# A change to a kernel

A Trainium2 kernel in raw Bass. Each change is traced through the code before it is run; then its result is given, and at the end why.

## The inputs

From the reference program:

~~~python
kernel_name = 'mk_adj_resnorm_d2_adj_r2_be4c98'
~~~

The reference program's inputs, by name, type and shape:

~~~text
x: float32 [64, 128, 512]
adj: float32 [128, 128]
L0_gnn_bias: float32 [128]
L1_gnn_W_lang: float32 [512, 512]
L1_gnn_W_grav: float32 [512, 512]
L1_gnn_W_V: float32 [512, 512]
L1_gnn_W_O: float32 [512, 512]
L1_gnn_gate_logit: float32 []
L1_gnn_log_sigma: float32 []
~~~

## The kernel

This version passes the check below. Parts that the changes do not touch are left out, as marked.

~~~python
from contextlib import ExitStack
import concourse.bass as bass
from concourse import mybir
F32 = mybir.dt.float32
F16 = mybir.dt.float16
BF16 = mybir.dt.bfloat16
I32 = mybir.dt.int32
ALU = mybir.AluOpType
ACT = mybir.ActivationFunctionType
AX = mybir.AxisListType
ABSMAX = bass.bass_isa.ReduceOp.absmax
P = 128
EXPONENT = 0x7F800000
def wait(eng, sem, value):
    if not isinstance(value, int) or value > 0:
        eng.wait_ge(sem, value)
def build(nc, x, adj, bias, wlT, wgT, wv, woT, gate, log_sigma, out):
    B, L, NODES = x.shape
    assert L == P and NODES % P == 0
    KB = NODES // P
    GB = 4
    NG = B // GB
    K_NEAR = max(int(NODES * 0.3), 1)
    ROUNDS = K_NEAR // 8
    LAST = K_NEAR % 8
    CB = 4
    NC = B // CB
    LG = P // CB
    CL = L // LG
    SLOTS = 6
    assert NG % 2 == 0 and NG >= 4 and NC % 2 == 0 and NC > SLOTS + 2 and LAST > 0
    N4 = GB * P
    X_HAT = 2.0 ** 12
    S_SCALE = 1.0 / (X_HAT * X_HAT * B)
    X_UP, W_UP, A_UP, H_UP, K_UP = 2.0 ** 13, 2.0 ** 14, 2.0 ** 12, 2.0 ** 8, 2.0 ** 14
    XW_DOWN, Z_DOWN, VO_DOWN, V_DOWN = 2.0 ** -17, 2.0 ** -16, 2.0 ** -22, 2.0 ** -16
    ALPHA = 1.0 / (X_UP * W_UP * XW_DOWN * A_UP)
    Z_UNIT = 1.0 / (H_UP * W_UP * Z_DOWN)
    BETA = 1.0 / (H_UP * W_UP * W_UP * VO_DOWN * W_UP * V_DOWN * K_UP)
    TAKEN, SELF, PAD = -1e30, -2e30, -3e30
    NORM_EPS, LN_EPS, ROW_EPS = 1e-12, 1e-5, 1e-8
    x_chunk = x.rearrange("(c b) (g l) n -> c (b g) l n", b=CB, g=LG)
    x_group = x.rearrange("(g b) l n -> g l b n", b=GB)
    out_group = out.rearrange("(g b) l n -> g l b n", b=GB)
    with ExitStack() as ctx:
        def sb(name, shape, dt=F32):
            return ctx.enter_context(nc.sbuf_tensor(name, shape, dt))
        def sem(name):
            return ctx.enter_context(nc.semaphore(name))
        bank = [ctx.enter_context(nc.psum_tensor(f"bank{i}", [P, 512], F32)) for i in range(8)]
# ... lines 51 to 55 left out
        PARTS = 3
# ... lines 57 to 81 left out
        up = sb("up", [P, 8])
        col = sb("col", [P, 16])
        D_MAX, D_POW, D_INV, ALPHA_C, CAP_C, KAPPA, W_L, W_G, BETA_C, T0, T1, HK = range(12)
        c1 = lambda i: col[:, i:i + 1]
        deg_m, deg_t, deg_u, dinv, dinv_col = (sb(n, [P, KB]) for n in ("deg_m", "deg_t", "deg_u", "dinv", "dinv_col"))
        top8 = sb("top8", [P, KB, 8])
        stats = sb("stats", [P, GB, 6])
        stats2 = sb("stats2", [P, GB, 6])
        mv = sb("mv", [P, GB, 2])
# ... lines 91 to 95 left out
        KIB = 1024
        arena = sb("arena", [P, 198 * KIB // 4])
        def at(start, free, dt=F32):
            size = (2 if dt == F16 else 4)
            n = 1
            for d in free:
                n *= d
            flat = arena[:, start // 4:(start + n * size) // 4]
            if dt == F16:
                flat = flat.bitcast(F16)
            if len(free) == 1:
                return flat
            names = "abcd"[:len(free)]
            spec = f"p ({' '.join(names)}) -> p {' '.join(names)}"
            return flat.rearrange(spec, **dict(zip(names, free)))
        TILES = B * L // P
# ... lines 112 to 115 left out
        S = at(176 * KIB, [KB, NODES])
        work = at(184 * KIB, [KB, NODES + 8])
        ssum = [at((193 + 2 * i) * KIB - KIB // 2, [NODES]) for i in range(2)]
        wT_h = [at((128 + 8 * i) * KIB, [KB, NODES], F16) for i in range(3)]
        wT_l = [at((132 + 8 * i) * KIB, [KB, NODES], F16) for i in range(3)]
        an_h = at(152 * KIB, [KB, NODES], F16)
        an_l = at(156 * KIB, [KB, NODES], F16)
        w_raw = [at(160 * KIB, [KB, NODES]), at(168 * KIB, [KB, NODES]),
                 at(88 * KIB, [KB, NODES]), at(96 * KIB, [KB, NODES])]
        A = work[:, :, 0:NODES]
        squares = at(120 * KIB, [KB, NODES])
        vo_h = [at(104 * KIB, [KB, NODES], F16), at(112 * KIB, [KB, NODES], F16)]
        vo_l = [at(108 * KIB, [KB, NODES], F16), at(116 * KIB, [KB, NODES], F16)]
        vo_raw = at(120 * KIB, [KB, NODES])
        vo_squares = at(80 * KIB, [KB, NODES])
        dinv_rep = at(168 * KIB, [KB, P])
        cross = rinv_rep
        xg = at(0, [GB, NODES])
        x_h = at(8 * KIB, [GB, NODES], F16)
        x_l = at(12 * KIB, [GB, NODES], F16)
        xw_h = at(16 * KIB, [GB, KB, P], F16)
# ... lines 137 to 150 left out
        kT_l = at(109 * KIB, [GB, P], F16)
        names = """consts_made picks_made const_steps small_in bias_in
            sq_ready ssum_ready nrm_ps nrm_in nrm_ready rinv_made rinv_ready spread_ps xn_ready xn_h_ready xn_l_ready gram_ps cross_out gram_full
            S_ready S_turned work_ready work_filled work_23_ready pick_steps A_ready stream_done
            w_in0 w_in1 w_in2 w_in3 magn_ready magn_x magn_all_ready magn_guarded magn_root scale_steps scale_ready
            adj_h_ready adj_l_ready w_scaled vo_out vo_magn_ready vo_magn_all vo_guarded vo_root vo_steps vo_up w_h_ready w_l_ready vo_ps vo_scaled
            deg_ps deg_steps deg_in deg_root dinv_ready dinv_ps d_ready an_h_ready an_l_ready an_f
# ... lines 158 to 167 left out
        def three(pe, dst, ah, al, bh, bl, start, stop):
            pe.matmul(dst, ah, bh, start=start, stop=False)
            pe.matmul(dst, ah, bl, start=False, stop=False)
            return pe.matmul(dst, al, bh, start=False, stop=stop)
        def h_rows(g, b):
            return s[("h_01_ready", "h_23_ready")[b // (GB // 2)]], g * (GB // 2) + (b % (GB // 2) + 1)
        def per_item(c):
            return c.unsqueeze(2).broadcast_to([P, GB, P])
        def for_items(m):
            return m.unsqueeze(1).broadcast_to([P, GB, P])
        block = ctx.enter_context(nc.Block())
        @block.sync
        def _(sp):
# ... lines 181 to 184 left out
            sp.dma_start(gate_c[:], gate.broadcast_to([P, 1])).then_inc(s["small_in"], 16)
            sp.dma_start(ls_c[:], log_sigma.broadcast_to([P, 1])).then_inc(s["small_in"], 16)
            for c in range(SLOTS, NC):
                sp.wait_ge(s["xn_l_ready"], c - SLOTS + 1)
                sp.dma_start(xc[c % SLOTS], x_chunk[c]).then_inc(x_loaded[c % SLOTS], 16)
            sp.wait_ge(s["ssum_ready"], NC)
            sp.dma_start(w_raw[0], wlT.rearrange("(k p) e -> p k e", p=P)).then_inc(s["w_in0"], 16)
            sp.dma_start(w_raw[1], wgT.rearrange("(k p) e -> p k e", p=P)).then_inc(s["w_in1"], 16)
            sp.wait_ge(s["gram_ps"], 4)
            sp.dma_start(w_raw[2], wv.rearrange("(k p) e -> p k e", p=P)).then_inc(s["w_in2"], 16)
            sp.dma_start(w_raw[3], woT.rearrange("(k p) e -> p k e", p=P)).then_inc(s["w_in3"], 16)
            sp.dma_start(xg, x_group[0]).then_inc(s["x_in"], 16)
            def load_x(g):
                sp.wait_ge(s["y_ready"], g * GB)
                sp.wait_ge(s["x_h_ready"], g)
                sp.wait_ge(s["x_l_ready"], g)
                sp.dma_start(xg, x_group[g]).then_inc(s["x_in"], 16)
            def store(g):
                sp.wait_ge(s["o_ready"], g * GB + GB)
                sp.dma_start(out_group[g], y2).then_inc(s["stored"], 16)
            load_x(1)
# ... lines 206 to 216 left out
        def _(pool):
# ... lines 218 to 226 left out
            pool.affine_select(out=ident[:], in_=ident[:], compare_op=ALU.not_equal, fill=1.0, base=0,
                               pattern=[[-1, P]], channel_multiplier=1).then_inc(s["consts_made"], 1)
            pool.affine_select(out=self_mark[:], in_=self_mark[:], compare_op=ALU.not_equal, fill=SELF, base=0,
                               pattern=[[-1, P]], channel_multiplier=1).then_inc(s["consts_made"], 1)
            pool.affine_select(out=item_of[:], in_=item_of[:], compare_op=ALU.is_ge, fill=0.0, base=0,
                               pattern=[[-LG, CB]], channel_multiplier=1).then_inc(cs, 1)
            pool.wait_ge(cs, 8)
            pool.affine_select(out=item_of[:], in_=item_of[:], compare_op=ALU.is_ge, fill=0.0, base=LG - 1,
                               pattern=[[LG, CB]], channel_multiplier=-1).then_inc(s["consts_made"], 1)
            pool.affine_select(out=pick_item[:], in_=pick_item[:], compare_op=ALU.is_ge, fill=0.0, base=0,
                               pattern=[[-PARTS, GB], [0, P]], channel_multiplier=1).then_inc(cs, 1)
            pool.wait_ge(cs, 9)
            pool.affine_select(out=pick_item[:], in_=pick_item[:], compare_op=ALU.is_ge, fill=0.0, base=PARTS - 1,
# ... lines 240 to 243 left out
            pool.affine_select(out=mask[:], in_=adj_sb[:], compare_op=ALU.not_equal, fill=0.0, base=0,
                               pattern=[[-1, P]], channel_multiplier=1).then_inc(s["consts_made"], 1)
            for c in range(NC):
                pool.wait_ge(s["xn_h_ready"], c + 1)
                o = slice(c * CL, (c + 1) * CL)
                pool.tensor_tensor(xn_l[:, o, :], xc[c % SLOTS], xn_h[:, o, :],
                                   ALU.subtract).then_inc(s["xn_l_ready"], 1)
            for i in range(KB // 2, KB):
                pool.wait_ge(s["work_filled"], i - KB // 2 + 1)
                pool.tensor_tensor(work[:, i, i * P:(i + 1) * P], work[:, i, i * P:(i + 1) * P], self_mark[:],
                                   ALU.add).then_inc(s["work_23_ready"], 1)
            pool.wait_ge(s["magn_ready"], 5)
            pool.wait_ge(s["magn_x"], 1)
            pool.partition_all_reduce(magn_all[:], magn[:], P, ABSMAX).then_inc(s["magn_all_ready"], 1)
            pool.wait_ge(s["magn_all_ready"], 1)
            pool.tensor_scalar(magn_all[:], magn_all[:], 1e-30, None, ALU.max).then_inc(s["magn_guarded"], 1)
            pool.wait_ge(s["adj_h_ready"], 2)
            pool.tensor_tensor(adj_l[:], adj_sb[:], adj_h[:], ALU.subtract).then_inc(s["adj_l_ready"], 1)
            pool.wait_ge(s["x_h_ready"], 1)
            pool.tensor_tensor(x_l, y, x_h, ALU.subtract).then_inc(s["x_l_ready"], 1)
            for i, (raw, hi, lo) in enumerate([(w_raw[0], wT_h[0], wT_l[0]), (w_raw[1], wT_h[1], wT_l[1]),
                                               (w_raw[2], vo_h[0], vo_l[0]), (w_raw[3], vo_h[1], vo_l[1])]):
                pool.wait_ge(s["w_h_ready"], i + 1)
                pool.tensor_tensor(lo, raw, hi, ALU.subtract).then_inc(s["w_l_ready"], 1)
            pool.wait_ge(s["vo_magn_ready"], 1)
            pool.partition_all_reduce(vo_magn[:, 1:2], vo_magn[:, 0:1], P, ABSMAX).then_inc(s["vo_magn_all"], 1)
            pool.wait_ge(s["vo_magn_all"], 1)
            pool.tensor_scalar(vo_magn[:, 1:2], vo_magn[:, 1:2], 1e-30, None, ALU.max).then_inc(s["vo_guarded"], 1)
            pool.wait_ge(s["w_h_ready"], 5)
            pool.tensor_tensor(wT_l[2], vo_raw, wT_h[2], ALU.subtract).then_inc(s["w_l_ready"], 1)
            def part(g, src, parts, used, steps, done):
                wait(pool, used, g)
# ... lines 276 to 295 left out
        def _(pe):
# ... lines 297 to 312 left out
            def cross_product(r, xh, xl, start, stop):
                mine = slice(r * P, (r + 1) * P)
                pe.matmul(cross_ps[r], xh[:, mine], xl[:, mine], start=start, stop=stop, skip_group_check=True)
# ... lines 316 to 336 left out
            def finish_diagonal(r):
                pe.wait_ge(s["cross_out"], r + 1)
                pe.matmul(bank[r][:, 0:P], ident[:], cross[:, r, :], start=False, stop=False, skip_group_check=True)
                pe.matmul(bank[r][:, 0:P], cross[:, r, :], ident[:], start=False, stop=True,
                          skip_group_check=True).then_inc(s["gram_full"], 1)
            def turn(dst, i, j):
                return pe.transpose(dst, S[:, i, j * P:(j + 1) * P], ident[:])
# ... lines 344 to 373 left out
            finish_diagonal(3)
            pe.wait_ge(s["S_ready"], 6)
            turn(bank[7][:, P:2 * P], 2, 3).then_inc(s["S_turned"], 1)
            pe.wait_ge(s["w_l_ready"], 4)
            for d in range(KB):
                for f in range(KB):
                    mm = three(pe, bank[d][:], vo_h[0][:, f, d * P:(d + 1) * P], vo_l[0][:, f, d * P:(d + 1) * P],
# ... lines 381 to 391 left out
            def mix_nodes(g):
                for b in range(GB):
                    pe.wait_ge(s["xw_l_ready"], g * GB + (b + 1))
                    wait(pe, s["zg_l_ready"], g * GB - GB + (b + 1) if not isinstance(g, int) or g > 0 else 0)
                    for k in range(KB):
                        if isinstance(g, int) and g == 0 and b == 0:
                            pe.wait_ge(s["an_l_ready"], k + 1)
                        mm = three(pe, bank[b][:], xw_h[:, b, k, :], xw_l[:, b, k, :],
                                   an_h[:, k, :], an_l[:, k, :], start=(k == 0), stop=(k == KB - 1))
                    mm.then_inc(s["mix_ps"], 1)
            h_bank = [bank[4], bank[5], bank[7], bank[3]]
            def turn_h(g, slot, b):
                pe.wait_ge(*h_rows(g, b))
                if b == 3 and not (isinstance(g, int) and g == 0):
                    pe.wait_ge(s["v_l_ready"], g * GB)
                for k in range(KB):
                    mm = pe.transpose(h_bank[b][:, k * P:(k + 1) * P], h[slot][:, b, k * P:(k + 1) * P], ident[:])
                mm.then_inc(s["hT_ps"], 1)
# ... lines 410 to 434 left out
            def part_rows(first, parts, done):
                pe.matmul(bank[6][0:GB * PARTS, first:first + P], parts[:].rearrange("p b i -> p (b i)"), ident_b[:],
                          start=True, stop=True).then_inc(done, 1)
            def along_rows(dst, rows, start, done):
                for b in range(GB):
                    mm = pe.matmul(dst[:, b * P:(b + 1) * P], pick_item[:, b, :], rows[:], start=(start and b == 0),
                                   stop=(b == GB - 1), skip_group_check=True)
                mm.then_inc(done, 1)
            def weighted(g, b):
                pe.wait_ge(s["v_l_ready"], g * GB + (b + 1))
                three(pe, bank[b][:], kT_h[:, b, :], kT_l[:, b, :], v_h[:, b, :], v_l[:, b, :],
                      start=True, stop=True).then_inc(s["out_ps"], 1)
            def body(g, slot, has_next):
                pe.wait_ge(s["hT_l_ready"], g * GB + GB)
                if isinstance(g, int) and g == 0:
                    project_z(g, 0, (s["mixed"], 0), s["zl_ps"])
                else:
                    project_z(g, 0, (s["y2_ready"], g * GB - GB), s["zl_ps"])
                if has_next:
                    project_x(g + 1)
                    project_z(g, 1, (s["xw_l_ready"], g * GB + GB), s["zg_ps"])
                    mix_nodes(g + 1)
                else:
                    project_z(g, 1, (s["zl_l_ready"], g * GB), s["zg_ps"])
                pe.wait_ge(s["zg_l_ready"], g * GB + GB)
                inner_products(g, 1, s["gg_ps"])
                inner_products(g, 0, s["gl_ps"])
                pe.wait_ge(s["w_l_ready"], 5)
                values(g, 0, not has_next, range(0, KB // 2))
                pe.wait_ge(s["sq_parted"], g + 1)
                wait(pe, s["kT_l_ready"], g)
                part_rows(0, sq_parts, s["sq_rows_ps"])
                values(g, 0, not has_next, range(KB // 2, KB))
                pe.wait_ge(s["sq_rows_ready"], g + 1)
                along_rows(bank[5], sq_rows, False, s["sq_ps"])
                values(g, 1, not has_next, range(0, KB // 2))
                pe.wait_ge(s["rn_parted"], g + 1)
                part_rows(P, rn_parts, s["rn_rows_ps"])
                values(g, 1, not has_next, range(KB // 2, KB))
                pe.wait_ge(s["rn_rows_ready"], g + 1)
                along_rows(bank[7], rn_rows, True, s["rm_ps"])
                values(g, 2, not has_next)
                values(g, 3, not has_next)
                pe.wait_ge(s["k_ready"], g + 1)
                for b in range(GB):
                    mm = pe.transpose(bank[6][:, b * P:(b + 1) * P], k_mix[:, b, :], ident[:])
                mm.then_inc(s["kT_ps"], 1)
                if has_next:
                    for b in range(GB):
                        turn_h(g + 1, 1 - slot, b)
                pe.wait_ge(s["kT_l_ready"], g + 1)
                for b in range(GB):
                    if b == GB - 1 and has_next:
                        pe.wait_ge(s["hT_l_ready"], g * GB + 2 * GB)
                    weighted(g, b)
# ... lines 490 to 501 left out
                mm = pe.transpose(bank[6][:, k * P:(k + 1) * P], dinv_rep[:, k, :], ident[:])
            mm.then_inc(s["dinv_ps"], 1)
            mix_nodes(0)
            for b in range(GB):
                turn_h(0, 0, b)
            body(0, 0, True)
            with pe.Fori(0, NG // 2 - 1) as j:
# ... lines 509 to 512 left out
        def _(act):
            def square(c):
                act.wait_ge(x_loaded[c % SLOTS], 16 * (c // SLOTS + 1))
                wait(act, s["ssum_ready"], c - 1)
                act.activation(sq[c % 2], xc[c % SLOTS], ACT.Square).then_inc(s["sq_ready"], 1)
            def root(c):
                act.wait_ge(s["nrm_in"], c + 1)
                act.activation(sqn[:], sqn[:], ACT.Sqrt).then_inc(s["nrm_ready"], 1)
# ... lines 521 to 526 left out
            def high(c):
                act.wait_ge(s["xn_ready"], c + 1)
                act.activation(xn_h[:, c * CL:(c + 1) * CL, :], xc[c % SLOTS], ACT.Copy).then_inc(s["xn_h_ready"], 1)
# ... lines 530 to 541 left out
            def s_out(dst, src):
                act.activation(dst, src, ACT.Copy, scale=S_SCALE).then_inc(s["S_ready"], 1)
            def cross_out(r):
                act.wait_ge(s["gram_ps"], r + 1)
                act.wait_ge(s["spread_ps"], NC)
                act.activation(cross[:, r, :], cross_ps[r], ACT.Copy).then_inc(s["cross_out"], 1)
            cross_out(0)
            cross_out(1)
            act.wait_ge(s["xn_l_ready"], NC)
            act.wait_ge(s["gram_full"], 2)
            s_out(S[:, 0, :], bank[0][:])
            s_out(S[:, 1, P:], bank[1][:, 0:NODES - P])
            act.wait_ge(s["S_turned"], 3)
            for dst, src in ((S[:, 1, 0:P], bank[7][:, 0:P]), (S[:, 2, 0:2 * P], bank[5][:, 0:2 * P]),
                             (S[:, 3, 0:2 * P], bank[6][:, 0:2 * P])):
                act.activation(dst, src, ACT.Copy).then_inc(s["S_ready"], 1)
            cross_out(2)
            cross_out(3)
            act.wait_ge(s["gram_full"], 3)
            s_out(S[:, 2, 2 * P:], bank[2][:, 0:2 * P])
            act.wait_ge(s["gram_full"], 4)
            s_out(S[:, 3, 3 * P:], bank[3][:, 0:P])
            act.wait_ge(s["S_turned"], 4)
            act.activation(S[:, 3, 2 * P:3 * P], bank[7][:, P:2 * P], ACT.Copy).then_inc(s["S_ready"], 1)
            for i in range(KB // 2, KB):
                if i == KB // 2:
                    act.wait_ge(s["S_ready"], 8)
                act.activation(work[:, i, 0:NODES], S[:, i, :], ACT.Copy).then_inc(s["work_filled"], 1)
            act.wait_ge(s["consts_made"], 4)
            for i in range(4):
                act.wait_ge(s[f"w_in{i}"], 16)
                if i:
                    act.wait_ge(s["magn_ready"], i)
                act.activation(squares, w_raw[i], ACT.Square, accum_out=magn[:, i:i + 1]).then_inc(s["magn_ready"], 1)
            act.wait_ge(s["magn_ready"], 4)
            act.activation(squares[:, 0, 0:P], adj_sb[:], ACT.Square,
                           accum_out=magn[:, 4:5]).then_inc(s["magn_ready"], 1)
            act.wait_ge(s["magn_guarded"], 1)
            act.activation(magn_all[:], magn_all[:], ACT.Sqrt).then_inc(s["magn_root"], 1)
            act.wait_ge(s["scale_ready"], 2)
            act.activation(adj_sb[:], adj_sb[:], ACT.Copy, scale=up[:, 4:5]).then_inc(s["adj_h_ready"], 1)
            act.wait_ge(s["adj_h_ready"], 1)
            act.activation(adj_h[:], adj_sb[:], ACT.Copy).then_inc(s["adj_h_ready"], 1)
            act.wait_ge(s["x_in"], 16)
            act.activation(y, xg, ACT.Copy, scale=up[:, 5:6]).then_inc(s["x_scaled"], 1)
            act.wait_ge(s["x_scaled"], 1)
            act.activation(x_h, y, ACT.Copy).then_inc(s["x_h_ready"], 1)
            for i, hi in enumerate([wT_h[0], wT_h[1], vo_h[0], vo_h[1]]):
                act.activation(w_raw[i], w_raw[i], ACT.Copy, scale=up[:, i:i + 1]).then_inc(s["w_scaled"], 1)
                act.wait_ge(s["w_scaled"], i + 1)
                act.activation(hi, w_raw[i], ACT.Copy).then_inc(s["w_h_ready"], 1)
            def x_high(g):
                act.wait_ge(s["x_in"], g * 16 + 16)
                wait(act, s["xw_ps"], g * GB)
                act.activation(x_h, xg, ACT.Copy, scale=up[:, 5:6]).then_inc(s["x_h_ready"], 1)
            def xw_high(g):
                for b in range(GB):
                    act.wait_ge(s["xw_ps"], g * GB + (b + 1))
                    act.activation(xw_h[:, b, :, :], bank[b][:], ACT.Copy, scale=XW_DOWN).then_inc(s["xw_h_ready"], 1)
# ... lines 601 to 607 left out
            def log_exp(g, t, ready, logged, done):
                act.wait_ge(ready, g + 1)
                act.activation(t[:, 1, :], t[:, 0, :], ACT.Ln).then_inc(logged, 1)
                act.wait_ge(logged, g + 1)
                act.activation(t[:, 2, :], t[:, 1, :], ACT.Exp, scale=-0.5).then_inc(done, 1)
# ... lines 613 to 637 left out
            def hT_high(g, b):
                act.wait_ge(s["hT_ps"], g * GB + (b + 1))
                act.activation(hT_h[:, :, b, :], bank[(4, 5, 7, 3)[b]][:].rearrange("p (k n) -> p k n", k=KB),
                               ACT.Copy, scale=H_UP).then_inc(s["hT_h_ready"], 1)
            def body(g, slot, has_next, has_second, has_previous):
                def z_high(i, ps, done, e):
                    act.wait_ge(ps, g * GB + (e + 1))
                    act.activation(z_h[i][:, e, :, :], bank[e][:].rearrange("p (b n) -> p b n", b=GB), ACT.Copy,
                                   scale=Z_DOWN).then_inc(done, 1)
                for e in range(KB):
                    z_high(0, s["zl_ps"], s["zl_h_ready"], e)
                    if e == 1 and has_previous:
                        log_exp(g - 1, ln2, s["ln2_var"], s["ln2_log"], s["ln2_exp"])
                if has_next:
                    xw_high(g + 1)
                for e in range(KB):
                    z_high(1, s["zg_ps"], s["zg_h_ready"], e)
                if has_next:
                    add_bias(g + 1)
                    log_exp(g + 1, ln1, s["ln1_var"], s["ln1_log"], s["ln1_exp"])
                act.wait_ge(s["sq_rows_ps"], g + 1)
                wait(act, s["sq_ps"], g)
                act.activation(sq_rows[:], bank[6][0:GB * PARTS, 0:P], ACT.Copy,
                               scale=-0.5).then_inc(s["sq_rows_ready"], 1)
                log_exp(g, nl, s["nl_in"], s["nl_log"], s["nl_exp"])
                def v_high(b):
                    act.wait_ge(s["v_ps"], g * GB + (b + 1))
                    act.activation(v_h[:, b, :], bank[b][:], ACT.Copy, scale=V_DOWN).then_inc(s["v_h_ready"], 1)
                act.wait_ge(s["sq_ps"], g + 1)
                act.wait_ge(s["hk_ready"], g + 1)
                wait(act, s["graph_steps"], g * 4)
                for b in range(GB):
                    ex = act.activation(e_g[:, b, :], bank[5][:, b * P:(b + 1) * P], ACT.Exp,
                                        scale=c1(KAPPA), bias=cf[:, 0, b:b + 1])
                ex.then_inc(s["e_ready"], 1)
                act.wait_ge(s["rn_rows_ps"], g + 1)
                wait(act, s["rm_ps"], g)
                act.activation(rn_rows[:], bank[6][0:GB * PARTS, P:2 * P], ACT.Copy).then_inc(s["rn_rows_ready"], 1)
                v_high(0)
                v_high(1)
                if has_next:
                    second_half(g + 1, 1 - slot)
                v_high(2)
                v_high(3)
                act.wait_ge(s["kT_ps"], g + 1)
                act.activation(kT_h, bank[6][:].rearrange("p (b n) -> p b n", b=GB), ACT.Copy,
                               scale=K_UP).then_inc(s["kT_h_ready"], 1)
                if has_next:
                    for b in range(GB):
                        hT_high(g + 1, b)
                if has_second:
                    x_high(g + 2)
# ... lines 690 to 706 left out
        def _(dve):
# ... lines 708 to 717 left out
            def inverse_norms(c):
                dve.wait_ge(s["nrm_ready"], c + 1)
                wait(dve, s["rinv_ready"], c)
                dve.reciprocal(rinv[:], sqn[:]).then_inc(s["rinv_made"], 1)
# ... lines 722 to 746 left out
                dve.tensor_copy(work[:, r, 0:NODES], S[:, r, :]).then_inc(s["work_ready"], 1)
# ... lines 748 to 750 left out
            def x_low(g):
                dve.wait_ge(s["x_h_ready"], g + 1)
                dve.scalar_tensor_tensor(x_l, xg, up[:, 5:6], x_h, ALU.mult,
                                         ALU.subtract).then_inc(s["x_l_ready"], 1)
            def xw_low(g):
                for b in range(GB):
                    dve.wait_ge(s["xw_h_ready"], g * GB + (b + 1))
                    dve.scalar_tensor_tensor(xw_l[:, b, :, :], bank[b][:].rearrange("p (k n) -> p k n", k=KB),
                                             XW_DOWN, xw_h[:, b, :, :], ALU.mult,
                                             ALU.subtract).then_inc(s["xw_l_ready"], 1)
            PICKS = 4 * (ROUNDS + 1) + 2
            def pick(pair, between):
                r0 = 2 * pair
                base = pair * PICKS
                ps = s["pick_steps"]
                if pair == 0:
                    dve.wait_ge(s["work_ready"], 5)
                else:
                    dve.wait_ge(s["work_23_ready"], 2)
                for i in range(ROUNDS + 1):
                    n = base + 4 * i
                    if i in between:
                        between[i]()
                    for t in range(2):
                        wait(dve, ps, n - 1 + t if i > 0 else 0)
                        dve.max(top8[:, r0 + t, :], work[:, r0 + t, :]).then_inc(ps, 1)
                    n += 2
                    if i == ROUNDS:
                        for t in range(2):
                            dve.wait_ge(ps, n - 1 + t)
                            dve.memset(top8[:, r0 + t, LAST:], PAD).then_inc(ps, 1)
                        n += 2
                    for t in range(2):
                        dve.wait_ge(ps, n - 1 + t)
                        dve.match_replace(work[:, r0 + t, :], top8[:, r0 + t, :], work[:, r0 + t, :],
                                          TAKEN).then_inc(ps, 1)
            def keep(pair, picked):
                for t in range(2):
                    r = 2 * pair + t
                    dve.wait_ge(s["pick_steps"], picked)
                    dve.scalar_tensor_tensor(A[:, r, :], work[:, r, 0:NODES], TAKEN, S[:, r, :],
                                             ALU.is_equal, ALU.mult).then_inc(s["A_ready"], 1)
            dve.wait_ge(s["consts_made"], 4)
            fill_work(0, 2)
            fill_work(1, 3)
            ss = s["scale_steps"]
            def powers():
                dve.wait_ge(s["magn_root"], 1)
                dve.tensor_scalar(pw[:].bitcast(I32), magn_all[:].bitcast(I32), EXPONENT, None,
                                  ALU.bitwise_and).then_inc(ss, 1)
            def inverses():
                dve.wait_ge(ss, 1)
                dve.reciprocal(ipw[:], pw[:]).then_inc(ss, 1)
            def scales():
                dve.wait_ge(ss, 2)
                dve.tensor_scalar(up[:, 0:5], ipw[:, 0:5], W_UP, None, ALU.mult).then_inc(s["scale_ready"], 1)
                dve.tensor_scalar(up[:, 5:6], ipw[:, 5:6], X_UP, None, ALU.mult).then_inc(s["scale_ready"], 1)
            pick(0, {ROUNDS - 2: powers, ROUNDS - 1: inverses, ROUNDS: scales})
            pick(1, {1: lambda: keep(0, PICKS)})
            keep(1, 2 * PICKS)
            xw_low(0)
            ds_ = s["deg_steps"]
            dve.wait_ge(s["deg_ps"], 1)
            dve.tensor_scalar(deg_m[:], bank[7][:, 0:KB], 1e-34, None, ALU.max).then_inc(s["deg_in"], 1)
            dve.tensor_scalar(dinv[:], bank[7][:, 0:KB], 0.0, None, ALU.is_gt).then_inc(ds_, 1)
            vs = s["vo_steps"]
            dve.wait_ge(s["vo_root"], 1)
# ... lines 818 to 971 left out
                def v_low(b):
                    dve.wait_ge(s["v_h_ready"], g * GB + (b + 1))
                    dve.scalar_tensor_tensor(v_l[:, b, :], bank[b][:], V_DOWN, v_h[:, b, :], ALU.mult,
                                             ALU.subtract).then_inc(s["v_l_ready"], 1)
# ... lines 976 to 1033 left out
def kernel(**inputs):
# ... lines 1035 to 1050 left out
    args = [nc.dram_tensor(f"in_{n}", a.shape, mybir.dt.from_np(a.dtype), kind="ExternalInput").ap()
            for n, a in arrays.items()]
    res = nc.dram_tensor("out_dram", arrays["x"].shape, F32, kind="ExternalOutput").ap()
# ... lines 1054 to 1057 left out
~~~

## The check

Each version is built for the chip and then run in the instruction-level simulator with its race detector on. The run must end, and the outputs must be finite and agree with the reference within bounds. A version can fail by a data race, a semaphore race, a deadlock, NaN or inf, wrong values, a read of memory that it has not written, or a refusal by the build. The simulator fills memory that was never written with NaN and refuses most reads of bytes that still belong to an earlier tile.

## Change 1, to the kernel above

~~~diff
--- before.py
+++ after.py
@@ -21,14 +21,14 @@
     GB = 4
     NG = B // GB
     K_NEAR = max(int(NODES * 0.3), 1)
-    ROUNDS = K_NEAR // 8
-    LAST = K_NEAR % 8
+    ROUNDS = 2
+    FIRST_GUESS, STEPS = 0.525, (0.2, 0.1, 0.05, 0.025)
     CB = 4
     NC = B // CB
     LG = P // CB
     CL = L // LG
     SLOTS = 6
-    assert NG % 2 == 0 and NG >= 4 and NC % 2 == 0 and NC > SLOTS + 2 and LAST > 0
+    assert NG % 2 == 0 and NG >= 4 and NC % 2 == 0 and NC > SLOTS + 2
     N4 = GB * P
     X_HAT = 2.0 ** 12
     S_SCALE = 1.0 / (X_HAT * X_HAT * B)
@@ -37,7 +37,7 @@
     ALPHA = 1.0 / (X_UP * W_UP * XW_DOWN * A_UP)
     Z_UNIT = 1.0 / (H_UP * W_UP * Z_DOWN)
     BETA = 1.0 / (H_UP * W_UP * W_UP * VO_DOWN * W_UP * V_DOWN * K_UP)
-    TAKEN, SELF, PAD = -1e30, -2e30, -3e30
+    TAKEN, SELF, PAD, ABOVE = -1e30, -2e30, -3e30, 1e20
     NORM_EPS, LN_EPS, ROW_EPS = 1e-12, 1e-5, 1e-8
     x_chunk = x.rearrange("(c b) (g l) n -> c (b g) l n", b=CB, g=LG)
     x_group = x.rearrange("(g b) l n -> g l b n", b=GB)
@@ -84,7 +84,16 @@
         D_MAX, D_POW, D_INV, ALPHA_C, CAP_C, KAPPA, W_L, W_G, BETA_C, T0, T1, HK = range(12)
         c1 = lambda i: col[:, i:i + 1]
         deg_m, deg_t, deg_u, dinv, dinv_col = (sb(n, [P, KB]) for n in ("deg_m", "deg_t", "deg_u", "dinv", "dinv_col"))
-        top8 = sb("top8", [P, KB, 8])
+        top8 = sb("top8", [P, 2, 8])
+        rank = sb("rank", [P, 8 * ROUNDS])
+        rank_i = sb("rank_i", [P, 8 * ROUNDS], I32)
+        cut = sb("cut", [P, 2, 8 * ROUNDS])
+        cut8 = sb("cut8", [P, 2, 8])
+        guess = sb("guess", [P, 12, 2])
+        row_stats = sb("row_stats", [P, 2, 6])
+        row_mv = sb("row_mv", [P, 2, 2])
+        most = sb("most", [P, 2, 2])
+        extra_i = sb("extra_i", [P, 4], I32)
         stats = sb("stats", [P, GB, 6])
         stats2 = sb("stats2", [P, GB, 6])
         mv = sb("mv", [P, GB, 2])
@@ -130,6 +139,7 @@
         vo_squares = at(80 * KIB, [KB, NODES])
         dinv_rep = at(168 * KIB, [KB, P])
         cross = rinv_rep
+        tally = at(152 * KIB, [2, NODES])
         xg = at(0, [GB, NODES])
         x_h = at(8 * KIB, [GB, NODES], F16)
         x_l = at(12 * KIB, [GB, NODES], F16)
@@ -151,7 +161,7 @@
         kT_l = at(109 * KIB, [GB, P], F16)
         names = """consts_made picks_made const_steps small_in bias_in
             sq_ready ssum_ready nrm_ps nrm_in nrm_ready rinv_made rinv_ready spread_ps xn_ready xn_h_ready xn_l_ready gram_ps cross_out gram_full
-            S_ready S_turned work_ready work_filled work_23_ready pick_steps A_ready stream_done
+            S_ready S_turned work_ready work_filled work_23_ready pick_steps need_ready most_ready var_ready deviation_ready more_steps0 more_steps1 rank_made A_ready stream_done
             w_in0 w_in1 w_in2 w_in3 magn_ready magn_x magn_all_ready magn_guarded magn_root scale_steps scale_ready
             adj_h_ready adj_l_ready w_scaled vo_out vo_magn_ready vo_magn_all vo_guarded vo_root vo_steps vo_up w_h_ready w_l_ready vo_ps vo_scaled
             deg_ps deg_steps deg_in deg_root dinv_ready dinv_ps d_ready an_h_ready an_l_ready an_f
@@ -228,6 +238,9 @@
                                pattern=[[-1, P]], channel_multiplier=1).then_inc(s["consts_made"], 1)
             pool.affine_select(out=self_mark[:], in_=self_mark[:], compare_op=ALU.not_equal, fill=SELF, base=0,
                                pattern=[[-1, P]], channel_multiplier=1).then_inc(s["consts_made"], 1)
+            pool.iota(rank_i[:], [[1, 8 * ROUNDS]], channel_multiplier=0).then_inc(s["rank_made"], 1)
+            pool.wait_ge(s["rank_made"], 1)
+            pool.tensor_copy(rank[:], rank_i[:]).then_inc(s["rank_made"], 1)
             pool.affine_select(out=item_of[:], in_=item_of[:], compare_op=ALU.is_ge, fill=0.0, base=0,
                                pattern=[[-LG, CB]], channel_multiplier=1).then_inc(cs, 1)
             pool.wait_ge(cs, 8)
@@ -248,6 +261,10 @@
                 o = slice(c * CL, (c + 1) * CL)
                 pool.tensor_tensor(xn_l[:, o, :], xc[c % SLOTS], xn_h[:, o, :],
                                    ALU.subtract).then_inc(s["xn_l_ready"], 1)
+            def neediest(pair):
+                pool.wait_ge(s["need_ready"], pair + 1)
+                pool.partition_all_reduce(most[:, pair, :], guess[:, 9, :], P, ABSMAX).then_inc(s["most_ready"], 1)
+            neediest(0)
             for i in range(KB // 2, KB):
                 pool.wait_ge(s["work_filled"], i - KB // 2 + 1)
                 pool.tensor_tensor(work[:, i, i * P:(i + 1) * P], work[:, i, i * P:(i + 1) * P], self_mark[:],
@@ -257,6 +274,7 @@
             pool.partition_all_reduce(magn_all[:], magn[:], P, ABSMAX).then_inc(s["magn_all_ready"], 1)
             pool.wait_ge(s["magn_all_ready"], 1)
             pool.tensor_scalar(magn_all[:], magn_all[:], 1e-30, None, ALU.max).then_inc(s["magn_guarded"], 1)
+            neediest(1)
             pool.wait_ge(s["adj_h_ready"], 2)
             pool.tensor_tensor(adj_l[:], adj_sb[:], adj_h[:], ALU.subtract).then_inc(s["adj_l_ready"], 1)
             pool.wait_ge(s["x_h_ready"], 1)
@@ -551,10 +569,14 @@
             act.wait_ge(s["gram_full"], 2)
             s_out(S[:, 0, :], bank[0][:])
             s_out(S[:, 1, P:], bank[1][:, 0:NODES - P])
+            def deviation(pair):
+                act.wait_ge(s["var_ready"], pair + 1)
+                act.activation(guess[:, 3, :], guess[:, 3, :], ACT.Sqrt).then_inc(s["deviation_ready"], 1)
             act.wait_ge(s["S_turned"], 3)
             for dst, src in ((S[:, 1, 0:P], bank[7][:, 0:P]), (S[:, 2, 0:2 * P], bank[5][:, 0:2 * P]),
                              (S[:, 3, 0:2 * P], bank[6][:, 0:2 * P])):
                 act.activation(dst, src, ACT.Copy).then_inc(s["S_ready"], 1)
+            deviation(0)
             cross_out(2)
             cross_out(3)
             act.wait_ge(s["gram_full"], 3)
@@ -567,6 +589,7 @@
                 if i == KB // 2:
                     act.wait_ge(s["S_ready"], 8)
                 act.activation(work[:, i, 0:NODES], S[:, i, :], ACT.Copy).then_inc(s["work_filled"], 1)
+            deviation(1)
             act.wait_ge(s["consts_made"], 4)
             for i in range(4):
                 act.wait_ge(s[f"w_in{i}"], 16)
@@ -758,32 +781,138 @@
                     dve.scalar_tensor_tensor(xw_l[:, b, :, :], bank[b][:].rearrange("p (k n) -> p k n", k=KB),
                                              XW_DOWN, xw_h[:, b, :, :], ALU.mult,
                                              ALU.subtract).then_inc(s["xw_l_ready"], 1)
-            PICKS = 4 * (ROUNDS + 1) + 2
-            def pick(pair, between):
+            MEAN, D, VAR, DEV, T, HIGH, COUNT, U, V, NEED, LEFT = range(11)
+            def pick(pair, n):
                 r0 = 2 * pair
-                base = pair * PICKS
                 ps = s["pick_steps"]
+                w = [work[:, r0 + t, :] for t in range(2)]
+                g = lambda i: guess[:, i, :]
                 if pair == 0:
                     dve.wait_ge(s["work_ready"], 5)
                 else:
                     dve.wait_ge(s["work_23_ready"], 2)
-                for i in range(ROUNDS + 1):
-                    n = base + 4 * i
-                    if i in between:
-                        between[i]()
+                    dve.wait_ge(s["most_ready"], 1)
+                for t in range(2):
+                    dve.bn_stats(row_stats[:, t, :], S[:, r0 + t, :]).then_inc(ps, 1)
+                n += 2
+                dve.wait_ge(ps, n)
+                for t in range(2):
+                    dve.bn_aggr(row_mv[:, t, :], row_stats[:, t, :]).then_inc(ps, 1)
+                n += 2
+                dve.wait_ge(ps, n)
+                others = NODES - 1.0
+                dve.tensor_scalar(g(MEAN), row_mv[:, :, 0], NODES / others, -1.0 / others, ALU.mult,
+                                  ALU.add).then_inc(ps, 1)
+                dve.tensor_scalar(g(VAR), row_mv[:, :, 1], NODES / others, None, ALU.mult).then_inc(ps, 1)
+                n += 2
+                dve.wait_ge(ps, n)
+                dve.tensor_scalar(g(D), g(MEAN), -1.0, 1.0, ALU.mult, ALU.add).then_inc(ps, 1)
+                n += 1
+                dve.wait_ge(ps, n)
+                dve.tensor_tensor(g(D), g(D), g(D), ALU.mult).then_inc(ps, 1)
+                n += 1
+                dve.wait_ge(ps, n)
+                dve.scalar_tensor_tensor(g(DEV), g(D), -1.0 / NODES, g(VAR), ALU.mult, ALU.add).then_inc(ps, 1)
+                n += 1
+                dve.wait_ge(ps, n)
+                dve.tensor_scalar(g(DEV), g(DEV), 1e-20, None, ALU.max).then_inc(s["var_ready"], 1)
+                dve.memset(g(HIGH), ABOVE).then_inc(ps, 1)
+                n += 1
+                dve.wait_ge(s["deviation_ready"], pair + 1)
+                dve.scalar_tensor_tensor(g(T), g(DEV), FIRST_GUESS, g(MEAN), ALU.mult, ALU.add).then_inc(ps, 1)
+                n += 1
+                for i in range(len(STEPS) + 1):
+                    dve.wait_ge(ps, n)
                     for t in range(2):
-                        wait(dve, ps, n - 1 + t if i > 0 else 0)
-                        dve.max(top8[:, r0 + t, :], work[:, r0 + t, :]).then_inc(ps, 1)
+                        dve.tensor_scalar(tally[:, t, :], w[t][:, 0:NODES], g(T)[:, t:t + 1], 0.0, ALU.is_gt, ALU.add,
+                                          accum_out=g(COUNT)[:, t:t + 1]).then_inc(ps, 1)
                     n += 2
-                    if i == ROUNDS:
-                        for t in range(2):
-                            dve.wait_ge(ps, n - 1 + t)
-                            dve.memset(top8[:, r0 + t, LAST:], PAD).then_inc(ps, 1)
+                    dve.wait_ge(ps, n)
+                    dve.tensor_scalar(g(U), g(COUNT), float(K_NEAR), ABOVE, ALU.is_gt, ALU.mult).then_inc(ps, 1)
+                    n += 1
+                    if i < len(STEPS):
+                        dve.tensor_scalar(g(V), g(COUNT), float(K_NEAR), 2 * STEPS[i], ALU.is_gt,
+                                          ALU.mult).then_inc(ps, 1)
+                        n += 1
+                        dve.wait_ge(ps, n)
+                        dve.tensor_tensor(g(U), g(U), g(T), ALU.add).then_inc(ps, 1)
+                        dve.scalar_tensor_tensor(g(V), g(V), -STEPS[i], g(DEV), ALU.add, ALU.mult).then_inc(ps, 1)
                         n += 2
+                        dve.wait_ge(ps, n)
+                        dve.tensor_tensor(g(HIGH), g(HIGH), g(U), ALU.min).then_inc(ps, 1)
+                        dve.tensor_tensor(g(T), g(T), g(V), ALU.add).then_inc(ps, 1)
+                        n += 2
+                    else:
+                        dve.wait_ge(ps, n)
+                        dve.tensor_tensor(g(U), g(U), g(T), ALU.add).then_inc(ps, 1)
+                        n += 1
+                        dve.wait_ge(ps, n)
+                        dve.tensor_tensor(g(HIGH), g(HIGH), g(U), ALU.min).then_inc(ps, 1)
+                        n += 1
+                dve.wait_ge(ps, n)
+                for t in range(2):
+                    dve.tensor_scalar(tally[:, t, :], w[t][:, 0:NODES], g(HIGH)[:, t:t + 1], 0.0, ALU.is_gt, ALU.add,
+                                      accum_out=g(COUNT)[:, t:t + 1]).then_inc(ps, 1)
+                n += 2
+                dve.wait_ge(ps, n)
+                dve.tensor_scalar(g(NEED), g(COUNT), -1.0, float(K_NEAR), ALU.mult, ALU.add).then_inc(s["need_ready"], 1)
+                for t in range(2):
+                    dve.scalar_tensor_tensor(w[t][:, 0:NODES], tally[:, t, :], TAKEN, w[t][:, 0:NODES], ALU.mult,
+                                             ALU.add).then_inc(ps, 1)
+                n += 2
+                dve.wait_ge(s["need_ready"], pair + 1)
+                dve.wait_ge(s["rank_made"], 2)
+                for t in range(2):
+                    dve.tensor_scalar(cut[:, t, :], rank[:], g(NEED)[:, t:t + 1], PAD, ALU.is_ge,
+                                      ALU.mult).then_inc(ps, 1)
+                n += 2
+                dve.tensor_scalar(g(LEFT), g(NEED), -8.0 * ROUNDS, None, ALU.add).then_inc(ps, 1)
+                n += 1
+                for i in range(ROUNDS):
+                    dve.wait_ge(ps, n)
                     for t in range(2):
-                        dve.wait_ge(ps, n - 1 + t)
-                        dve.match_replace(work[:, r0 + t, :], top8[:, r0 + t, :], work[:, r0 + t, :],
-                                          TAKEN).then_inc(ps, 1)
+                        dve.max(top8[:, t, :], w[t]).then_inc(ps, 1)
+                    n += 2
+                    dve.wait_ge(ps, n)
+                    dve.tensor_tensor(top8[:], top8[:], cut[:, :, 8 * i:8 * (i + 1)], ALU.add).then_inc(ps, 1)
+                    dve.memset(work[:, r0:r0 + 2, NODES:], PAD).then_inc(ps, 1)
+                    n += 2
+                    dve.wait_ge(ps, n)
+                    for t in range(2):
+                        dve.match_replace(w[t], top8[:, t, :], w[t], TAKEN).then_inc(ps, 1)
+                    n += 2
+                dve.wait_ge(s["most_ready"], pair + 1)
+                dve.tensor_reduce(most[:, pair, 0:1], most[:, pair, :], AX.X, ALU.max).then_inc(ps, 1)
+                n += 1
+                dve.wait_ge(ps, n)
+                dve.tensor_scalar(extra_i[:, 2 * pair:2 * pair + 1], most[:, pair, 0:1], 7.0 - 8 * ROUNDS, 8.0, ALU.add,
+                                  ALU.max).then_inc(ps, 1)
+                n += 1
+                dve.wait_ge(ps, n)
+                dve.tensor_scalar(extra_i[:, 2 * pair + 1:2 * pair + 2], extra_i[:, 2 * pair:2 * pair + 1], 0xF8, None,
+                                  ALU.bitwise_and).then_inc(ps, 1)
+                n += 1
+                dve.wait_ge(ps, n)
+                extra = dve.value_load(extra_i[0:1, 2 * pair + 1:2 * pair + 2], min_val=8, max_val=K_NEAR)
+                ms = s[f"more_steps{pair}"]
+                dve.memset(cut8[:], 0.0).then_inc(ms, 8)
+                with dve.Fori(0, extra, 8) as i:
+                    dve.wait_ge(ms, i * 6 + 8)
+                    for t in range(2):
+                        dve.tensor_scalar(cut8[:, t, :], rank[:, 0:8], g(LEFT)[:, t:t + 1], PAD, ALU.is_ge, ALU.mult)
+                    dve.memset(work[:, r0:r0 + 2, NODES:], PAD).then_inc(ms, 8)
+                    dve.wait_ge(ms, i * 6 + 16)
+                    dve.tensor_scalar(g(LEFT), g(LEFT), -8.0, None, ALU.add).then_inc(ms, 8)
+                    dve.max(top8[:, 0, :], w[0])
+                    dve.max(top8[:, 1, :], w[1]).then_inc(ms, 8)
+                    dve.wait_ge(ms, i * 6 + 32)
+                    dve.tensor_tensor(top8[:], top8[:], cut8[:], ALU.add).then_inc(ms, 8)
+                    dve.wait_ge(ms, i * 6 + 40)
+                    dve.memset(g(U), 0.0)
+                    dve.match_replace(w[0], top8[:, 0, :], w[0], TAKEN).then_inc(ms, 8)
+                    dve.match_replace(w[1], top8[:, 1, :], w[1], TAKEN).then_inc(ms, 8)
+                dve.wait_ge(ms, extra * 6 + 8)
+                return n
             def keep(pair, picked):
                 for t in range(2):
                     r = 2 * pair + t
@@ -805,9 +934,13 @@
                 dve.wait_ge(ss, 2)
                 dve.tensor_scalar(up[:, 0:5], ipw[:, 0:5], W_UP, None, ALU.mult).then_inc(s["scale_ready"], 1)
                 dve.tensor_scalar(up[:, 5:6], ipw[:, 5:6], X_UP, None, ALU.mult).then_inc(s["scale_ready"], 1)
-            pick(0, {ROUNDS - 2: powers, ROUNDS - 1: inverses, ROUNDS: scales})
-            pick(1, {1: lambda: keep(0, PICKS)})
-            keep(1, 2 * PICKS)
+            picked = pick(0, 0)
+            keep(0, picked)
+            powers()
+            inverses()
+            scales()
+            picked = pick(1, picked)
+            keep(1, picked)
             xw_low(0)
             ds_ = s["deg_steps"]
             dve.wait_ge(s["deg_ps"], 1)
~~~

### Trace

1. Hunks in diff order, without judgement.
 - Constants: `ROUNDS = 2`, `FIRST_GUESS`, four `STEPS`; `LAST` goes; `ABOVE = 1e20` added.
 - SBUF tensors: `top8` shrinks to [P,2,8]; `rank`, `rank_i`, `cut`, `cut8`, `guess`, `row_stats`, `row_mv`, `most`, `extra_i` added.
 - Arena: `tally` at 152 KiB, [2, NODES].
 - Semaphores: `need_ready`, `most_ready`, `var_ready`, `deviation_ready`, `more_steps0/1`, `rank_made`.
 - Pool: iota into `rank_i`, copy to `rank`, `neediest(0)` before the self marks, `neediest(1)` after `magn_guarded`.
 - ACT: `deviation(0)` after three S copies, `deviation(1)` after the `work_filled` loop.
 - DVE: `pick` rewritten with threshold search, two fixed rounds and a runtime loop.
 - DVE call order: `pick(0)`, `keep(0)`, `powers`, `inverses`, `scales`, `pick(1)`, `keep(1)`.

2. Space. The new tensors add 64+64+128+64+96+48+16+16+16 = 512 bytes per partition, and `top8` gives back 64. The growth is small and the total cannot be formed, because allocations are left out.

3. `tally` covers 152 to 156 KiB, the bytes of `an_h`. Could an earlier occupant still be live? The arena lines for `xc` and `xn_h` are left out. `pick(0)` reads S rows 0 and 1, which ACT writes only after `act.wait_ge(s["xn_l_ready"], NC)`, so every `xc` slot has been consumed by then. If 152 KiB is an `xc` slot, that line closes it; the exact map is unseen. The later user `an_h` depends on A and on the degrees, hence on the picks.

4. Rank constants. `rank_i` increments `rank_made` to 1, Pool waits for it, and the copy brings it to 2. DVE waits for 2 before `cut`. The wait between the Pool instructions satisfies the Trainium skill's GPSIMD page, which says consecutive Pool instructions are no barrier. Pool reaches this early, waiting for nothing from DVE.

5. `pick(0, 0)`, semaphore counts. `bn_stats` gives ps=2, `bn_aggr` 4, MEAN and VAR 6, D 7, D squared 8, DEV 9. The clamp of DEV goes to `var_ready` = 1, and HIGH's memset brings ps to 10. DVE waits `deviation_ready` 1, then T brings ps to 11. In each of four trips there are 2+1+1+2+2 = 8 increments: 11 to 43. The fifth trip adds 2+1+1+1 = 5: 48. The final tally gives 50, the work updates 52, `cut` 54, LEFT 55. Each of two rounds adds 2+2+2: 67. The three `most`/`extra_i` steps give 70. Each wait matches its count, so `keep(0, 70)` is satisfiable.

6. Does ACT reach `deviation(0)` without DVE being stuck? ACT's nearest preceding waits are `gram_full` 2 and `S_turned` 3, which concern rows 0 and 1 and the turned blocks. `deviation(0)` waits `var_ready` 1. DVE raises that after `work_ready` 5, which needs S rows 0 and 1; those come from `s_out` twice and the first turned copy, all before `deviation(0)` in ACT's stream. `fill_work` is partly left out, but the calls name S counts 2 and 3. This handshake ends.

7. `neediest(0)` sits on Pool ahead of the marks for rows 2 and 3. It waits `need_ready` 1 from `pick(0)`, before which DVE needs only `deviation_ready` 1. Pool's earlier work is the `xn_l` stream, already complete. `most_ready` becomes 1 and DVE proceeds. For pair 1, DVE's `most_ready` 1 wait protects NEED from being overwritten while Pool reads it.

8. Runtime loop. The memset of `cut8` raises `ms` to 8. In a trip at i=0 the six increments of 8 come from PAD's memset (16), LEFT (24), the second max (32), the add (40), and the two match_replaces (48, 56). Waits are 8, 16, 32, 40. At i=8 the base is 48 and the first wait is 56, which matches. For a last trip with `extra` = 16, the closing wait is 104 = 8 + 2·48. `extra` is a multiple of 8 through the 0xF8 mask and at least 8. Do instructions without an increment leave a hole? The two `cut8` writes and the first max precede an incrementing instruction on VectorE's strict FIFO queue, and the waits at 32 and 16 sit on that later instruction. No fault follows from the printed lines.

9. Operands. `accum_out` targets are [P,1] slices of `guess`; `partition_all_reduce` has [P,2] in and out, all SBUF, so Pool touches no PSUM. The integer AND works on `extra_i` as I32. Nothing printed is illegal by a page of the Trainium skill.

10. Next come `keep(0)` and then `powers()`. Its first line is `dve.wait_ge(s["magn_root"], 1)`. Who raises `magn_root`? Only `act.activation(magn_all[:], magn_all[:], ACT.Sqrt).then_inc(s["magn_root"], 1)` in the printed code. On ACT that line stands after the four `squares` activations and the `adj_sb` one.

11. What does ACT have to pass before it? After the `work_filled` loop the stream reads `deviation(1)`, whose first line is `act.wait_ge(s["var_ready"], pair + 1)`, so `var_ready` ≥ 2. The value after `pick(0)` is 1 from step 5, since each `pick` increments it once, with the DEV clamp. The second increment sits in `pick(1, picked)`.

12. Where is `pick(1)` on DVE? After `powers()`, `inverses()` and `scales()`. The DVE stream is therefore held at `magn_root` ≥ 1 before it can raise `var_ready` to 2, while ACT is held at `var_ready` ≥ 2 before it can raise `magn_root`. Could Pool break the cycle? Pool waits `magn_ready` 5, whose increments come from ACT behind `deviation(1)`. It contributes nothing to `var_ready`. Could ACT be reordered? Each engine executes its own stream, and the wait stands ahead in it. The cycle closes on every schedule.

13. Did the old version have it? There `powers` stood inside `pick(0)`, but ACT had no wait on DVE's second pick, so `magn_root` came on its own. The new `deviation(1)` supplies the missing edge.

14. Remaining place: `neediest(1)` lies after `magn_guarded`, which is on the far side of the same blockage. It adds no other cycle, and is never reached.

15. Weighing. The cycle DVE(`magn_root`) → ACT(`var_ready` 2) → DVE(`pick(1)`) is certain on every schedule. The space and arena questions are only unseen, and the pair 0 counts agree. The forecast is that pair 0 is picked and kept, and then the kernel stops with DVE, ACT and Pool waiting for ever.

Verdict before the run: it deadlocks (chance of passing: 3 in 100).

### Result

The version deadlocked.

~~~text
DeadlockException: Deadlock detected!
simulate(): machine quiescent with 45 timeline(s) still parked — deadlock:
  core 0 I-1376: parked on SemWait { wait: SyncWait { sync_type: semaphore, id: 156, ant_name: Some("w_l_ready"), wait_mode: sem_ge_imm, wait_value: Some(4), wait_reg: None }, receive_overhead_ns: 29 }
  core 0 I-1393: parked on Device
~~~

## Trying a fix

Steps 10 to 12 found this fault: `powers()` waits `magn_root` 1, ACT waits `var_ready` 2 first. The printed `w_l_ready` 4 at I-1376 is PE's downstream wait; the rest is cut. A repair must let `magn_root` precede `deviation(1)`; moving that call keeps the early scales.

~~~diff
--- before.py
+++ after.py
@@ -590,5 +590,4 @@
                     act.wait_ge(s["S_ready"], 8)
                 act.activation(work[:, i, 0:NODES], S[:, i, :], ACT.Copy).then_inc(s["work_filled"], 1)
-            deviation(1)
             act.wait_ge(s["consts_made"], 4)
             for i in range(4):
@@ -602,4 +601,5 @@
             act.wait_ge(s["magn_guarded"], 1)
             act.activation(magn_all[:], magn_all[:], ACT.Sqrt).then_inc(s["magn_root"], 1)
+            deviation(1)
             act.wait_ge(s["scale_ready"], 2)
             act.activation(adj_sb[:], adj_sb[:], ACT.Copy, scale=up[:, 4:5]).then_inc(s["adj_h_ready"], 1)
~~~

ACT now raises `magn_root` without the second pick, so DVE passes `powers()` and reaches `pick(1)`, whose `var_ready` 2 releases `deviation(1)`. Pool reaches `neediest(1)` after `magn_guarded`, and DVE raises `scale_ready` 2 before ACT needs it. No count changes. The risk is a fault the deadlock hid: the second pick, its runtime loop and the arena bytes of `tally` are not yet proven. The printed waits order them, so passing is likelier than not. Chance of passing: 80 in 100.

The patched version passed the check.

The run confirms that moving `deviation(1)` behind the `magn_root` increment cures the deadlock in the simulator; the patched version was not run on a chip. Nothing of the change is given up: DVE already raises `var_ready` 2 only after `magn_root`. The three scale calls could instead follow `pick(1, picked)`, with `deviation(1)` left where it was. So the try's "A repair must let `magn_root` precede `deviation(1)`" is too strong: the second `var_ready` increment may also be freed from `magn_root`. That form was not run. The forecast's "The printed waits order them" is too strong for `tally`, whose earlier occupants rest on left-out arena lines.

## Why change 1 failed

The rule comes from the code: a stream halts at a wait, so no increment behind that wait may be needed to satisfy it, directly or through another engine. Before the change ACT took no value from a pick on its way to the magnitude root. The Trainium skill's page on debugging hangs lists unsatisfiable semaphore waits as a cause, so a chip would hang too (not run).

The trace in hindsight. The forecast was right. Steps 10 to 12 decided it and hold. Recounted: the new tensors take 512 bytes, `ps` ends at 70 for pair 0, and the loop's closing wait for `extra` = 16 is 104. Step 3 rested on the left-out arena map and weighed only `xc`; the patched version passed with `tally` in place, so the race detector found no fault there, though the map stays unseen. Step 6 leaned on the partly left-out `fill_work`; the pass shows that its handshake ends. Step 7 said that DVE needs only `deviation_ready` 1 before `need_ready`, but `pick(0, 0)` also waits for `work_ready` 5, as step 6 had it. The `most_ready` 1 wait that step 7 credits for pair 1 repeats one that `pick(0, 0)` makes before its runtime loop, so NEED was already protected. Step 8 left `dve.memset(g(U), 0.0)` out of its list of instructions without an increment; the patch leaves that loop as it was, and it passed in the simulator. The trace named no second fault, and the run showed none.

To carry over. When a change adds a cross-engine handshake once per phase, list for each engine the order of waits and increments, and check that no phase's wait stands ahead of an increment that another engine needs, directly or through a third, before it can satisfy that wait.
